# A change to a kernel

A Trainium2 kernel in Tile. Each change is traced through the code before it is run; then its result is given, and at the end why.

## The inputs

From the reference program:

~~~python
kernel_name = 'mk_cond_resid_d2_seqx_r8_4ef627'
~~~

The reference program's inputs, by name, type and shape:

~~~text
x: float32 [64, 32, 512]
itok_B_0_15: int32 [64]
itok_Bx16_0_63: int32 [64, 16]
itok_B_207_1644: int32 [64]
L0_cond_weights: float32 [16, 32, 32]
L1_cond_Wq: float32 [4096, 512]
L1_cond_Wk: float32 [1024, 512]
L1_cond_Wv: float32 [1024, 512]
L1_cond_Wo: float32 [512, 4096]
L1_cond_q_norm_w: float32 [128]
L1_cond_k_norm_w: float32 [128]
L1_cond_k_cache: float32 [64, 32, 8, 128]
L1_cond_v_cache: float32 [64, 32, 8, 128]
~~~

## The kernel

This version passes the check below. Parts that the changes do not touch are left out, as marked.

~~~python
import math
from collections import defaultdict
from contextlib import ExitStack
import numpy as np
import concourse.bass as bass
import concourse.tile as tile
from concourse import mybir
from concourse.masks import make_identity
from concourse._compat import with_exitstack
F32 = mybir.dt.float32
I32 = mybir.dt.int32
AF = mybir.ActivationFunctionType
ALU = mybir.AluOpType
AX = mybir.AxisListType
PSUM = bass.MemoryType.PSUM
DRAM = bass.MemoryType.DRAM
P = 128
B, S, HID = 64, 32, 512
D, HQ, HK = 128, 32, 8
REP = HQ // HK
PAGES, PSIZE, NPP = 64, 32, 16
L = NPP * PSIZE
LK = L + S
NCOND = 16
BT = P // S
NT = B // BT
NHH = 2
GH = HK // NHH
QH = GH * REP
KC = HID // P
VC = L // P
THETA = 10000.0
EPS = 1e-6
SCALE = 1.0 / math.sqrt(D)
NEG = -1e30
PSLOT = P // PSIZE
TWO_PI = 2.0 * math.pi
# ... lines 38 to 40 left out
ROUND = 12582912.0
PI_IN = 3.1415925
RAW = 3
SLABS = 2
KH = 3
KEEP = 2
WARM = 10
TRIG = 2
DEN_LOW, DEN_HIGH = 1e-15, 1e15
# ... lines 50 to 70 left out
):
    nc = tc.nc
    HD = D // 2
    const = ctx.enter_context(tc.tile_pool(name="const", bufs=1))
    dram = ctx.enter_context(tc.tile_pool(name="dram", bufs=1, space=DRAM))
# ... lines 76 to 79 left out
    cond_row = const.tile([1, NT, BT], I32, tag="cond", name="cond_row")
    lens_sb = const.tile([P, NT], I32, tag="lens", name="lens_sb")
    freq = const.tile([P, HD], F32, tag="freq", name="freq")
    norm_w = {}
    for name in ("q", "k"):
        norm_w[name] = const.tile([P, D], F32, tag=f"norm_{name}", name=f"norm_{name}")
    pages_sb = const.tile([B, NPP], I32, tag="pages", name="pages_sb")
    part_i = const.tile([P, 1], I32, tag="part_i", name="part_i")
    nc.gpsimd.iota(part_i, pattern=[[0, 1]], base=0, channel_multiplier=1)
    ident = const.tile([P, P], F32, tag="ident", name="ident")
    make_identity(nc, ident)
    row_i = const.tile([P, 1], I32, tag="row_i", name="row_i")
    nc.vector.tensor_scalar(row_i, part_i, S - 1, None, ALU.bitwise_and)
    row = const.tile([P, 1], F32, tag="row", name="row")
    nc.vector.tensor_copy(row, row_i)
    bds = [const.tile([P, P], F32, tag=f"bd{i}", name=f"bd{i}") for i in range(2)]
    for bd in bds:
        nc.vector.memset(bd, 0.0)
    part = const.tile([P, 1], F32, tag="part", name="part")
    nc.vector.tensor_copy(part, part_i)
    valid = const.tile([P, B, VC], F32, tag="valid", name="valid")
    v_row = const.tile([P, B * VC], I32, tag="v_row", name="v_row")
    pos = const.tile([P, NT], F32, tag="pos", name="pos")
    lens_all = const.tile([P, B], F32, tag="lens_all", name="lens_all")
    half_pi = const.tile([P, 1], F32, tag="half_pi", name="half_pi")
    minus_half = const.tile([P, GH], F32, tag="minus_half", name="minus_half")
    rden = const.tile([P, NT * BT, GH], F32, tag="rden", name="rden")
    counts = const.tile([P, NHH], F32, tag="counts", name="counts")
    def positions():
        nc.vector.memset(half_pi, math.pi / 2)
        nc.vector.memset(minus_half, -0.5)
        nc.vector.tensor_copy(pos, lens_sb)
        nc.vector.tensor_scalar(pos, pos, row, None, ALU.add)
# ... lines 113 to 128 left out
    def sines(trig, tmp):
        _, turns, red = (tmp[:, i, :] for i in range(3))
        nc.scalar.activation(trig[:, 1, :, :].rearrange("p t f -> p (t f)"), red, AF.Sin)
        nc.scalar.activation(turns, red, AF.Abs)
        nc.scalar.activation(
            trig[:, 0, :, :].rearrange("p t f -> p (t f)"),
            turns,
            AF.Sin,
            bias=half_pi,
            scale=-1.0,
        )
    def cached_rows(pages_at, lens_at):
        row2 = const.tile([P, 1], F32, tag="row2", name="row2")
        nc.vector.tensor_scalar(row2, row, float(NHH), None, ALU.mult)
        nc.vector.tensor_scalar(
            v_row, pages_at, float(PSIZE * NHH), row2, ALU.mult, ALU.add
        )
        nc.vector.tensor_copy(lens_all, lens_at)
        for c in range(VC):
            key = const.tile([P, 1], F32, tag=f"key{c}", name=f"key{c}")
            nc.vector.tensor_scalar_add(key, part, float(c * P))
            nc.vector.tensor_scalar(valid[:, :, c], lens_all, key, None, ALU.is_gt)
    def other_half(by):
        nc.gpsimd.tensor_scalar(v_row, v_row, by, None, ALU.add)
    x1t_d = [
        dram.tile([P, KC * P], F32, tag=f"x1t_d{t}", name=f"x1t_d{t}") for t in range(NT)
    ]
    acc_d = [dram.tile([P, HID], F32, tag=f"acc_d{t}", name=f"acc_d{t}") for t in range(NT)]
    rot_d = {
        (t, kind): dram.tile([P, 2 * D], F32, tag=f"rot_d{kind}{t}", name=f"rot_d{kind}{t}")
        for t in range(NT)
        for kind in "qk"
    }
    sums_d = [
        [
            dram.tile([P, 3, 2 * 512], F32, tag=f"sums_d{hh}{k}", name=f"sums_d{hh}{k}")
# ... lines 165 to 168 left out
    heads_d = [
        dram.tile([GH + 1, P, 4 * P], F32, tag=f"heads_d{n}", name=f"heads_d{n}")
        for n in range(NHH * NT)
    ]
    def run(exact):
        with ExitStack() as pools:
            steps_of(exact, pools)
    def steps_of(exact, pools):
        def pool(name, bufs, **kw):
            return pools.enter_context(
                tc.tile_pool(name=f"{name}_{int(exact)}", bufs=bufs, **kw)
            )
        wpool = pool("weights", 1)
        kv = pool("kv", 1 if exact else 2)
        act = pool("act", 2)
        work = pool("work", 2)
        small = pool("small", 4)
        if exact:
# ... lines 187 to 189 left out
            ps_p = pool("ps_p", 2, space=PSUM)
        else:
            ps_s = pool("ps_s", 2, space=PSUM)
            ps_o = pool("ps_o", 2, space=PSUM)
            ps_p = pool("ps_p", BT, space=PSUM)
        uid = f"x{int(exact)}"
        v_bufs = [
            wpool.tile([P, VC, GH, D + 1], F32, tag=f"v{i}", name=f"v{i}_{uid}")
            for i in range(2)
        ]
        vn_bufs = [
            wpool.tile([P, GH, D + 1], F32, tag=f"vn{i}", name=f"vn{i}_{uid}")
            for i in range(2)
        ]
        if exact:
            rows = wpool.tile([P, 4, GH + 1, P], F32, tag="rows", name=f"rows_{uid}")
        q_cols = wpool.tile([P, BT - 1, GH + 1, P], F32, tag="q_cols", name=f"q_cols_{uid}")
        q_last = [
            wpool.tile([P, GH + 1, P], F32, tag=f"q_last{i}", name=f"q_last{i}_{uid}")
# ... lines 209 to 212 left out
        def load_w(kind, hh, g=0, part=slice(0, 4), eng=nc.sync):
            if kind == "q":
                src = wq[:, (hh * QH + g * REP) * D : (hh * QH + (g + 1) * REP) * D]
            elif kind == "o":
                src = wo[(hh * QH + g * REP) * D : (hh * QH + (g + 1) * REP) * D, :]
            else:
                src = (wk if kind == "k" else wv)[:, hh * GH * D : (hh + 1) * GH * D]
            if part.start == 0:
                wt[kind, hh, g] = wpool.tile(
                    [P, 4, 512], F32, tag=f"w{kind}{g}", name=f"w{kind}{g}_{hh}_{uid}"
                )
            t = wt[kind, hh, g]
            if kind == "o" and not exact:
                src = src.rearrange("(h j p) e -> h p j e", h=REP, p=S)
                for h in range(part.start, part.stop):
                    nc.sync.dma_start(t[h * S : (h + 1) * S, :, :], src[h])
                return
            eng.dma_start(t[:, part, :], src.rearrange("(c p) e -> p c e", p=P)[:, part, :])
        def load_parts(which, hh, at):
            if 0 <= at < 2 * len(which):
                kind, g = which[at // 2]
                load_w(kind, hh, g, slice(at % 2 * 2, at % 2 * 2 + 2))
        outputs = [("o", g) for g in range(GH)]
        def conditions(t, kind):
            _, number = nc.values_load_multi_w_load_instructions(
                cond_row[:, t, :],
                engines=[kind],
                min_val=0,
                max_val=NCOND - 1,
                skip_runtime_bounds_check_because="a batch's condition is one of those there are",
            )
            return number
        def load_cond_weights(t, eng=nc.sync, kind=mybir.EngineType.SP):
            number = conditions(t, kind)
            for i in range(BT):
                blk = slice(i * S, (i + 1) * S)
                eng.dma_start(
                    bds[t % 2][blk, blk],
                    w_cond.rearrange("(n s) e -> n s e", s=S)[bass.ds(number[i], 1)].rearrange(
                        "o s e -> (o s) e"
                    ),
                )
        last_k = []
        def load_k(hh, b, first_pages):
            k_raw = kv.tile([P, NPP, GH, PSIZE], F32, tag="k_t", name=f"k_t_{hh}_{b}_{uid}")
            with ExitStack() as order:
                if exact and last_k:
                    order.enter_context(tc.issue_after(last_k[0]))
                _, page = nc.values_load_multi_w_load_instructions(
# ... lines 262 to 267 left out
            def load_page(j):
                ins = nc.sync.dma_start(
                    k_raw[:, j, :, :].rearrange("p g r -> p (g r)"),
                    kt[hh, bass.ds(page[j], 1)].rearrange("o d e -> (o d) e"),
                )
                if exact:
                    r, c = j % BT * PSIZE, j // BT
                    ins = nc.sync.dma_start(
                        v_bufs[b % 2][r : r + PSIZE, c, :, 0:D],
                        vc.rearrange("(p r h) (g d) -> p h r g d", r=PSIZE, h=NHH, g=GH)[
# ... lines 278 to 285 left out
        def fetch(n, c, **place):
            place = place or {"tag": "raw", "bufs": RAW}
            if c == 0 and n == NT * BT:
                other_half(1.0)
            b = n % (NT * BT)
            raw = work.tile([P, GH, D], F32, name=f"raw_{b}_{c}_{uid}", **place)
            nc.gpsimd.indirect_dma_start(
                out=raw.rearrange("p g d -> p (g d)"),
                out_offset=None,
# ... lines 295 to 300 left out
        def mask_v(b, c, raw):
            ok = valid[:, b, c : c + 1]
            nc.scalar.activation(v_bufs[b % 2][:, c, :, 0:D], raw, AF.Copy, scale=ok)
        def mask_ones(b):
            nc.gpsimd.tensor_copy(
                v_bufs[b % 2][:, :, :, D], valid[:, b, :].unsqueeze(2).to_broadcast([P, VC, GH])
            )
        class Step:
            def __init__(self, n):
                self.n, self.hh, self.t = n, n // NT, n % NT
                self.name = f"{n}_{uid}"
                self.pair, self.rows, self.rot = None, {}, {}
        def x1_a(st):
            tag = "sums" if st.n in (2, 3, 5) and not exact else "acc"
            st.acc = work.tile([P, HID], F32, tag=tag, name=f"acc_{st.name}", bufs=2)
            src = acc_d[st.t] if st.hh else x[st.t * P : (st.t + 1) * P, :]
            nc.sync.dma_start(st.acc, src)
        def x1_t(st):
            if st.hh:
                st.x1t = work.tile([P, KC, P], F32, tag="x1t", name=f"x1t_{st.name}", bufs=1)
                nc.sync.dma_start(st.x1t.rearrange("p c q -> p (c q)"), x1t_d[st.t])
        def x1_c(st):
            if st.hh:
                return
            pm = ps_p.tile([P, 512], F32, tag="pp", name=f"pmix_{st.name}")
            nc.tensor.matmul(pm, bds[st.t % 2], st.acc, start=True, stop=True)
            nc.vector.tensor_tensor(st.acc, pm, st.acc, ALU.add)
        def x1_b(st):
            if st.hh:
                return
            pm = ps_p.tile([P, KC, P], F32, tag="pp", name=f"px1t_{st.name}")
            for c in range(KC):
                nc.tensor.transpose(pm[:, c, :], st.acc[:, c * P : (c + 1) * P], ident)
            if st.pair is None:
                st.x1t = work.tile(
                    [P, KC, P], F32, tag="x1t" if exact else "u3", name=f"x1t_{st.name}", bufs=1
                )
            nc.scalar.copy(st.x1t, pm)
            if st.n or exact:
                keep_x1t(st, nc.scalar)
        def keep_x1t(st, eng):
            eng.dma_start(x1t_d[st.t], st.x1t.rearrange("p c q -> p (c q)"))
        def keep_x1(st):
            nc.sync.dma_start(acc_d[st.t], st.acc)
        trigs = {}
        def new_trig(t0):
            trig = spare.get(("trig", t0))
            if trig is None:
                trig = work.tile(
                    [P, 2, TRIG, HD], F32, tag="trig", name=f"trig{t0}_{uid}", bufs=1
                )
            trigs[t0 // TRIG] = trig
            return trigs[t0 // TRIG]
        def rot_tile(st, kind):
            table = work.tile([P, 2, 2, HD], F32, tag="rot", name=f"rot_{kind}_{st.name}", bufs=2)
            st.rot[kind] = table
            return table
        def rot_tables(st, kinds=("q", "k")):
            trig = trigs[st.t // TRIG]
            c, s = trig[:, 0, st.t % TRIG, :], trig[:, 1, st.t % TRIG, :]
            for kind in kinds:
                w, table = norm_w[kind], rot_tile(st, kind)
                w1, w2 = w[:, 0:HD], w[:, HD:D]
                nc.gpsimd.tensor_tensor(table[:, 0, 0, :], w1, c, ALU.mult)
                nc.gpsimd.tensor_tensor(table[:, 0, 1, :], w2, c, ALU.mult)
                nc.vector.scalar_tensor_tensor(
                    table[:, 1, 0, :], w2, -1.0, s, ALU.mult, ALU.mult
                )
                nc.gpsimd.tensor_tensor(table[:, 1, 1, :], w1, s, ALU.mult)
        def keep_rot(st, kind, eng=nc.sync):
            eng.dma_start(rot_d[st.t, kind], st.rot[kind].rearrange("p a e f -> p (a e f)"))
        def load_rot(st, kind):
            nc.sync.dma_start(rot_tile(st, kind).rearrange("p a e f -> p (a e f)"), rot_d[st.t, kind])
        def project(st, w, name):
            pp = ps_p.tile([P, 512], F32, tag="pp", name=name)
            for c in range(KC):
                nc.tensor.matmul(
                    pp, st.x1t[:, c, :], w[:, c, :], start=(c == 0), stop=(c == KC - 1)
                )
            return pp
        def norm_rope(st, pp, name, kind, to=None):
            cw, sw = st.rot[kind][:, 0], st.rot[kind][:, 1]
            p4 = pp.rearrange("p (h e f) -> p h e f", h=4, e=2)
            sq = work.tile([P, 4, D], F32, tag="w2", name=f"sq_{name}", bufs=1)
            nc.scalar.activation(
                sq.rearrange("p h d -> p (h d)"), pp, AF.Square, scale=1.0 / math.sqrt(D)
            )
            ms = small.tile([P, 4], F32, tag="ms", name=f"ms_{name}")
            nc.vector.tensor_reduce(ms, sq, AX.X, ALU.add)
            nc.vector.tensor_scalar_add(ms, ms, EPS)
            rs = small.tile([P, 4], F32, tag="rs", name=f"rs_{name}")
            nc.gpsimd.tensor_tensor(rs, ms, minus_half, ALU.pow)
            r = work.tile([P, 4, 2, HD], F32, tag="w1", name=f"rope_{name}", bufs=1)
            u = work.tile([P, 4, 2, HD], F32, tag="w2", name=f"ropeu_{name}", bufs=1)
            nc.vector.tensor_tensor(
                r.rearrange("p h e f -> p h (e f)"),
                pp.rearrange("p (h d) -> p h d", h=4),
                cw.rearrange("p e f -> p (e f)").unsqueeze(1).to_broadcast([P, 4, D]),
                ALU.mult,
            )
            for e in range(2):
                nc.vector.tensor_tensor(
                    u[:, :, e, :],
                    p4[:, :, 1 - e, :],
                    sw[:, e, :].unsqueeze(1).to_broadcast([P, 4, HD]),
                    ALU.mult,
                )
            nc.vector.tensor_tensor(r, r, u, ALU.add)
            rd = r.rearrange("p h e f -> p h (e f)")
            nc.vector.tensor_tensor(
                rd if to is None else to, rd, rs.unsqueeze(2).to_broadcast([P, 4, D]), ALU.mult
            )
            return rd
        def transposed(rd, name):
            pt = ps_p.tile([P, 4, P], F32, tag="pp", name=f"pt_{name}")
            for h in range(4):
                nc.tensor.transpose(pt[:, h, :], rd[:, h, :], ident)
            return pt
        def columns(st, bt):
            return q_last[st.n % 2] if bt == BT - 1 else q_cols[:, bt]
        kept = []
        def turn_rows(st, i, rd):
            part = work.tile([P, 4, P], F32, tag="slab", name=f"rows{i}_{st.name}", bufs=SLABS)
            nc.vector.transpose(
                part.rearrange("p k (h s) -> p h k s", h=4),
                rd.rearrange("p h (k d) -> p h k d", k=4),
            )
            kept.append(
                lambda: nc.sync.dma_start(
                    heads_d[st.n][i], part.rearrange("p k c -> p (k c)")
                )
            )
        def spread(st, batches):
            src = heads_d[st.n].rearrange("i (b d) (k c) -> b k d i c", b=BT, k=4)
            for bt in batches:
                for k in range(4):
                    nc.sync.dma_start(columns(st, bt)[k * S : (k + 1) * S, :, :], src[bt, k])
        def by_tensor(st):
            return st.n < 2 or exact
        EARLY = {0: "z", 1: "u2", 2: "sums"}
        def finish(st, i, pp, name, kind):
            if by_tensor(st):
                if exact:
                    to = rows[:, :, i, :]
                else:
                    tag = EARLY.get(i, "slab")
                    to = work.tile(
                        [P, 4, P],
                        F32,
                        tag=tag,
                        name=f"rows{i}_{st.name}",
                        bufs={"slab": SLABS, "sums": 2}.get(tag, 1),
                    )
                st.rows[i] = to
                norm_rope(st, pp, name, kind, to)
            else:
                turn_rows(st, i, norm_rope(st, pp, name, kind))
        def to_columns(st, i, copy=nc.scalar.copy):
            pt = transposed(st.rows[i], f"{i}_{st.name}")
            p4 = pt.rearrange("p h (b s) -> p b h s", b=BT)
            n = BT - 1
            copy(q_cols[:, :, i, :].rearrange("p b (h s) -> p b h s", h=4), p4[:, 0:n])
            copy(columns(st, n)[:, i, :].rearrange("p (h s) -> p h s", h=4), p4[:, n])
        def k_a(st):
            name = f"k_{st.name}"
            finish(st, GH, project(st, wt["k", st.hh, 0], f"pp_{name}"), name, "k")
        def k_b(st):
            to_columns(st, GH)
        def v_a(st):
            v_copy(st, v_product(st))
        def v_product(st):
            return project(st, wt["v", st.hh, 0], f"pp_v_{st.name}")
        def new_v(st):
            st.vn = vn_bufs[st.n % 2]
            return st.vn[:, :, 0:D]
        def v_copy(st, pp):
            nc.scalar.copy(new_v(st), pp.rearrange("p (g d) -> p g d", g=GH))
        def q_a(st, g):
            name = f"q_{st.name}_{g}"
            finish(st, g, project(st, wt["q", st.hh, g], f"pp_{name}"), name, "q")
        def q_b(st, g):
            to_columns(st, g)
        SETS = [(("q", 0), ("q", 1)), (("q", 2), ("q", 3)), (("k", 0), ("v", 0))]
        A11, A12, A21, A22, S1, S2, S4 = range(7)
        S3 = A21
        class Pair:
            def __init__(self, m):
                self.both = steps[2 * m], steps[2 * m + 1]
                self.hh, self.name = self.both[0].hh, f"{m}_{uid}"
                for st in self.both:
                    st.pair = self
        def pair_x(pair):
            pair.x = work.tile([P, 7, 2, P], F32, tag="x", name=f"x_{pair.name}", bufs=1)
            for i, st in enumerate(pair.both):
                st.x1t = pair.x[:, 2 * i : 2 * i + 2].rearrange("p a c q -> p (a c) q")
        def load_x(pair):
            for i, st in enumerate(pair.both):
                nc.sync.dma_start(st.x1t.rearrange("p c q -> p (c q)"), x1t_d[st.t])
        def sums_x(pair):
            a = lambda i: pair.x[:, i].rearrange("p c q -> p (c q)")
            nc.vector.tensor_tensor(a(S1), a(A21), a(A22), ALU.add)
            nc.vector.tensor_tensor(a(S2), a(S1), a(A11), ALU.subtract)
            nc.vector.tensor_tensor(a(S4), a(A12), a(S2), ALU.subtract)
            nc.vector.tensor_tensor(a(S3), a(A11), a(A21), ALU.subtract)
        def halves(hh, k):
            w0, w1 = (wt[kind, hh, g] for kind, g in SETS[k])
            flat = lambda w, i: w[:, 2 * i : 2 * i + 2, :].rearrange("p c e -> p (c e)")
            return flat(w0, 0), flat(w0, 1), flat(w1, 0), flat(w1, 1)
        def sums_tile(name):
            return work.tile([P, 2 * 512], F32, tag="sums", name=name, bufs=2)
        made = {}
        def sums_w(hh, k):
            b11, _, b12, b22 = halves(hh, k)
            nc.vector.tensor_tensor(b12, b12, b11, ALU.subtract)
            t2, t3 = (sums_tile(f"t{i}_{hh}{k}") for i in (2, 3))
            nc.vector.tensor_tensor(t2, b22, b12, ALU.subtract)
            nc.vector.tensor_tensor(t3, t2, b11, ALU.subtract)
            made[hh, k] = t2, t3
        def sums_w4(hh, k):
            for i, t in enumerate(made[hh, k]):
                nc.sync.dma_start(sums_d[hh][k][:, i, :], t)
            t2 = made[hh, k][0]
            nc.vector.tensor_tensor(t2, halves(hh, k)[1], t2, ALU.subtract)
            kept.append(lambda: nc.sync.dma_start(sums_d[hh][k][:, 2, :], t2))
            return t2
        def load_sums(pair, k, i):
            t = sums_tile(f"t{i + 2}_{pair.name}_{k}")
            nc.sync.dma_start(t, sums_d[pair.hh][k][:, i, :])
            pair.t[k, i] = t
        def products(pair, k, first):
# ... lines 531 to 534 left out
            def product(bank, i, w, start=False):
                for c in range(2):
                    nc.tensor.matmul(
                        bank,
                        pair.x[:, i, c, :],
                        w[:, c * 512 : (c + 1) * 512],
                        start=start and c == 0,
                        stop=c == 1,
                        skip_group_check=not start,
                    )
            def bank(what):
                return ps_p.tile([P, 512], F32, tag="pp", name=f"{what}_{name}")
            def temp(what):
                return work.tile([P, 512], F32, tag=what, name=f"{what}_{name}", bufs=1)
            def add(to, a, b):
                nc.vector.tensor_tensor(to, a, b, ALU.add)
            def done(st, e, src):
                kind, g = e
                finish(st, g if kind == "q" else GH, src, f"{kind}{g}_{st.name}", kind)
            t = {}
            def p1_p6():
                t[2], t[3] = made[pair.hh, k] if first else (pair.t[k, 0], pair.t[k, 1])
                b11, t["b21"], t[1], t["b22"] = halves(pair.hh, k)
                t["a"], t["b"] = bank("pa"), bank("pb")
                product(t["a"], A11, b11, True)
                t["z"] = temp("z")
                nc.scalar.copy(t["z"], t["a"])
                product(t["b"], S2, t[2], True)
                t["u2"] = temp("u2")
                add(t["u2"], t["b"], t["z"])
                if first:
                    t[4] = sums_w4(pair.hh, k)
            def p5_p2():
                t["c"] = bank("pc")
                product(t["c"], S1, t[1], True)
                product(t["a"], A12, t["b21"])
                done(s0, e0, t["a"])
            def p7():
                product(t["b"], S3, t[3])
                t["u3"] = temp("u3")
                add(t["u3"], t["b"], t["z"])
                if e1[0] == "v":
                    p4 = lambda a: a.rearrange("p (g d) -> p g d", g=GH)
                    add(new_v(s1), p4(t["u3"]), p4(t["c"]))
                else:
                    add(t["u3"], t["c"], t["u3"])
                    done(s1, e1, t["u3"])
            def p4_p3():
                if not first:
                    t[4] = pair.t[k, 2]
                product(t["b"], A22, t[4])
                add(t["z"], t["b"], t["z"])
                product(t["c"], S4, t["b22"])
                if e1[0] == "v":
                    p4 = lambda a: a.rearrange("p (g d) -> p g d", g=GH)
                    add(new_v(s0), p4(t["u2"]), p4(t["c"]))
                else:
                    add(t["u2"], t["c"], t["u2"])
                done(s1, e0, t["z"])
# ... lines 594 to 596 left out
        def out_proj(st, part, halfway=None):
            if part.start == 0:
                st.po = ps_p.tile([P, HID], F32, tag="pp", name=f"pout_{st.name}")
            for i in range(part.start, part.stop):
                if halfway and i == 3 * QH // 4:
                    halfway()
                nc.tensor.matmul(
# ... lines 604 to 608 left out
                )
            if part.stop == QH:
                nc.vector.tensor_tensor(st.acc, st.po, st.acc, ALU.add)
                if exact or st is steps[-1]:
                    store(st)
        def store(st):
            nc.sync.dma_start(
                out[st.t * P : (st.t + 1) * P, :] if st.hh else acc_d[st.t], st.acc
            )
        def reload(st):
            st.acc = work.tile([P, HID], F32, tag="acc", name=f"res_{st.name}", bufs=2)
            nc.sync.dma_start(st.acc, acc_d[st.t])
        def new_ot(st):
            st.ot = act.tile([P, QH, P], F32, tag="ot", name=f"ot_{st.name}", bufs=1)
        class Batch:
            def __init__(self, st, bt, first_pages=NPP):
                self.st, self.bt = st, bt
                self.n = st.n * BT + bt
                self.name = f"{st.name}_{bt}"
                self.b = st.t * BT + bt
                self.k_raw, self.pages_left = load_k(st.hh, self.b, first_pages)
                self.k, self.pr = {}, {}
                self.v_t = v_bufs[self.b % 2]
            def fill(self, c):
                mask_v(self.b, c, raws.pop((self.n, c)))
                if c == 0:
                    mask_ones(self.b)
        def queries(ba, g):
            return columns(ba.st, ba.bt)[:, g, :]
        def head_keys(ba, g, eng=None):
            k = spare.get(("kh", ba.n, g))
            if k is None:
                k = work.tile([P, L], F32, tag="kh", name=f"kh_{ba.name}_{g}", bufs=KH)
            k = k.rearrange("p (j r) -> p j r", r=PSIZE)
            if eng is nc.scalar:
                nc.scalar.copy(k, ba.k_raw[:, :, g, :])
            else:
                last["dve"] = nc.vector.tensor_copy(k, ba.k_raw[:, :, g, :]).ins
            ba.k[g] = k.rearrange("p j r -> p (j r)")
        def scores(ba, g):
            ps = ps_s.tile([P, VC, P], F32, tag="ps", name=f"ps_{ba.name}_{g}")
# ... lines 650 to 658 left out
            if pr is None:
                pr = work.tile([P, VC * P], F32, tag="pr", name=f"pr_{ba.name}_{g}", bufs=2)
# ... lines 661 to 663 left out
        def new_scores(st):
            ps = ps_p.tile([P, GH, P], F32, tag="pp", name=f"psn_{st.name}")
            for g in range(GH):
                for bt in range(BT):
                    own = slice(bt * S, (bt + 1) * S)
                    nc.tensor.matmul(
                        ps[own, g, :],
                        columns(st, bt)[:, GH, g * S : (g + 1) * S],
                        columns(st, bt)[:, g, :],
                        start=True,
                        stop=True,
                    )
            st.pn = work.tile([P, GH, P], F32, tag="pn", name=f"pn_{st.name}", bufs=1)
            nc.scalar.activation(st.pn, ps, AF.Exp, scale=SCALE)
        def new_values(st, g0):
            if g0 == 0:
                st.nv = work.tile(
                    [P, BT, GH, D + 1], F32, tag="nv", name=f"nv_{st.name}", bufs=1
                )
            pv = [
                ps_p.tile([P, 2, D + 1], F32, tag="pp", name=f"pnv_{st.name}_{g0}_{bt}")
                for bt in range(BT)
            ]
            for i in range(2):
                for bt in range(BT):
                    own = slice(bt * S, (bt + 1) * S)
                    nc.tensor.matmul(
                        pv[bt][:, i, :],
                        st.pn[own, g0 + i, :],
                        st.vn[own, g0 + i, :],
                        start=True,
                        stop=True,
# ... lines 696 to 698 left out
        def values(ba, g):
            if g % 2 == 0:
                ba.po = ps_o.tile([P, 2, D + 1], F32, tag="po", name=f"po_{ba.name}_{g}")
# ... lines 702 to 709 left out
            if g == 1:
                ba.o = work.tile(
                    [P, GH, D],
                    F32,
                    tag="pn" if ba.bt in (1, 2) else "o",
                    name=f"o_{ba.name}",
                    bufs=1,
                )
            if g % 2:
                both = slice(g - 1, g + 1)
                t = ba.st.nv[:, ba.bt, both, :]
                nc.vector.tensor_tensor(t, ba.po, t, ALU.add)
# ... lines 722 to 728 left out
                )
        def turn(ba, heads=slice(0, GH)):
            nc.vector.transpose(
                ba.st.ot[:, heads.start * REP : heads.stop * REP, ba.bt * S : (ba.bt + 1) * S],
                ba.o[:, heads, :].rearrange("p g (j d) -> p (g j) d", d=S),
            )
        def exact_batch(ba, key_no):
            st, bt = ba.st, ba.bt
            vn_b = kv.tile([S, GH, D + 1], F32, tag="vn_b", name=f"vn_b_{ba.name}")
            nc.scalar.dma_start(vn_b, st.vn[bt * S : (bt + 1) * S, :, :])
            mask = kv.tile([P, LK], F32, tag="mask", name=f"mask_{ba.name}")
# ... lines 740 to 742 left out
            for g in range(GH):
                name = f"{ba.name}_{g}"
                q = queries(ba, g)
                ps = ps_s.tile([P, LK], F32, tag="ps", name=f"ps_{name}")
# ... lines 747 to 749 left out
                nc.tensor.matmul(
                    ps[:, L:LK],
                    q,
                    columns(st, bt)[:, GH, g * S : (g + 1) * S],
                    start=True,
                    stop=True,
                )
                p = work.tile([P, LK], F32, tag="sm", name=f"sm_{name}")
                nm = small.tile([P, 1], F32, tag="nm", name=f"nm_{name}")
# ... lines 759 to 761 left out
                den = small.tile([P, 1], F32, tag="den", name=f"den_{name}")
                nc.scalar.activation(p, p, AF.Exp, bias=nm, scale=-1.0, accum_out=den)
                rd = small.tile([P, 1], F32, tag="rd", name=f"rd_{name}")
                nc.vector.reciprocal(rd, den)
                nc.vector.tensor_scalar(p, p, rd, None, ALU.mult)
                pt = ps_t.tile([P, VC, P], F32, tag="pt", name=f"ppt_{name}")
                for c in range(VC):
                    nc.tensor.transpose(pt[:, c, :], p[:, c * P : (c + 1) * P], ident)
                po = ps_o.tile([P, 2, P], F32, tag="po", name=f"po_{name}")
                nc.tensor.transpose(po[0:S, 1, :], p[:, L:LK], ident)
                pts = work.tile([P, VC + 1, P], F32, tag="pts", name=f"pts_{name}")
# ... lines 773 to 787 left out
        steps = [Step(n) for n in range(NHH * NT)]
        if not exact:
            nc.scalar.dma_start(cond_row, cond.rearrange("(i s) t -> s t i", s=S)[0:1])
            nc.scalar.dma_start(pages_sb, pages)
            nc.gpsimd.dma_start(norm_w["q"], qn_w.partition_broadcast(P))
            nc.gpsimd.dma_start(norm_w["k"], kn_w.partition_broadcast(P))
        if exact:
            nc.gpsimd.memset(vn_bufs[0], 0.0)
            nc.gpsimd.memset(vn_bufs[1], 0.0)
            key_no = wpool.tile([P, LK], F32, tag="key_no", name="key_no")
            key_no_i = work.tile([P, LK], I32, tag="sm", name="key_no_i")
            nc.gpsimd.iota(key_no_i, pattern=[[1, LK]], base=0, channel_multiplier=0)
            nc.vector.tensor_copy(key_no, key_no_i)
            nc.vector.memset(key_no[:, L:LK], -1e9)
            for st in steps:
                if st.t == 0:
                    load_w("k", st.hh)
                    load_w("v", st.hh)
                    for g in range(GH):
                        load_w("q", st.hh, g)
                        load_w("o", st.hh, g)
                if not st.hh:
                    load_cond_weights(st.t)
                x1_a(st)
# ... lines 812 to 814 left out
                if st.t % TRIG == 0:
                    tmp = work.tile([P, 3, TRIG * HD], F32, tag="w1", name=f"ang_{st.name}", bufs=1)
# ... lines 817 to 826 left out
                for bt in range(BT):
                    exact_batch(Batch(st, bt), key_no)
                out_proj(st, slice(0, QH))
            return
        first, second = steps[0:2]
        x1_a(first)
        w_all = work.tile([S, NCOND, S], F32, tag="pr", name="w_all", bufs=2)
        nc.sync.dma_start(w_all, w_cond.rearrange("(n s) e -> s n e", s=S))
        load_w("q", 0, 0)
        load_w("q", 0, 1)
        nc.scalar.dma_start(lens_sb, lens)
        nc.scalar.dma_start(freq, inv_freq.partition_broadcast(P))
        load_w("k", 0, eng=nc.gpsimd)
        early = work.tile([P, 7 * 2 * P], F32, tag="x", name="early", bufs=1)
        spare["kh", 0, GH - 1], spare["pr", 0, 2] = early[:, 0:512], early[:, 512:1024]
# ... lines 842 to 845 left out
        nc.scalar.dma_start(lens_at, lens_row.partition_broadcast(P))
        load_w("q", 0, 2, eng=nc.gpsimd)
        batch = Batch(first, 0)
        load_w("v", 0)
        x1_a(second)
        def keep_warm(n):
            warm = ps_p.tile([P, P], F32, tag="pp", name="warm")
            for _ in range(n):
                nc.tensor.matmul(warm, ident, ident, start=True, stop=True)
        keep_warm(WARM)
        number = conditions(0, mybir.EngineType.DVE)
        for i in range(BT):
            blk = slice(i * S, (i + 1) * S)
            nc.vector.tensor_copy(
                bds[0][blk, blk], w_all[:, bass.ds(number[i], 1), :].rearrange("p o e -> p (o e)")
# ... lines 861 to 866 left out
        trig = work.tile([P, 3, TRIG * HD], F32, tag="w1", name="trig0", bufs=1)
# ... lines 868 to 876 left out
        trig = work.tile([P, 3, TRIG * HD], F32, tag="w1", name="trig1", bufs=1)
# ... lines 878 to 880 left out
        table = small.tile([P, 1], F32, tag="rs", name="table")
# ... lines 882 to 885 left out
        fetch(0, 2)
        keep_x1t(first, nc.gpsimd)
        for kind in "qk":
            keep_rot(first, kind, nc.gpsimd)
        q_a(first, 1)
        fetch(0, RAW, tag="pn", bufs=1)
# ... lines 892 to 896 left out
        head_keys(batch, 2, nc.scalar)
        head_keys(batch, 3, nc.scalar)
        scores(batch, 0)
        for part in (0, 1, 2):
            load_parts(outputs, 0, part)
        after = Batch(first, 2)
        new = v_product(first)
        q_b(first, 1)
        for c in (0, 1):
            batch.fill(c)
            fetch(1, c)
        v_copy(first, new)
        x1_c(second)
        batch.fill(2)
        fetch(1, 2)
        batch.fill(3)
        scores(batch, 1)
        values(batch, 0)
        q_a(first, 3)
        q_b(first, 2)
        x1_b(second)
        head_keys(later, 0, nc.scalar)
        head_keys(later, 1, nc.scalar)
        rot_tables(second)
        k_a(second)
        q_b(first, 3)
        scores(batch, 2)
        scores(batch, 3)
        new_scores(first)
        scores(later, 0)
        new_values(first, 0)
        values(batch, 1)
        values(batch, 2)
        new_values(first, 2)
        for c in range(VC):
            later.fill(c)
            fetch(1 + (c + RAW) // VC, (c + RAW) % VC)
        head_keys(later, 2)
        head_keys(later, 3)
        opening.close()
        pairs = [Pair(m) for m in range(2, NHH * NT // 2)]
        for pair in pairs:
            pair.t = {}
        plan = defaultdict(list)
        def at(n, slot, *work_of):
            plan[n, slot].extend(work_of)
        def classic(st, n, v_at):
            at(n, 2, lambda: rot_tables(st))
            at(n, 3, lambda: k_a(st))
            for kind in "qk":
                at(n, 3, lambda kind=kind: kept.append(lambda: keep_rot(st, kind)))
            for g in range(GH):
                at(n, 4 + g, lambda g=g: q_a(st, g))
            at(n, v_at, lambda: v_a(st))
        def input_of(st, n, load, weights, mix, turned_at):
            at(weights[0], weights[1], lambda: load_cond_weights(st.t))
            at(load[0], load[1], lambda: x1_a(st))
            at(n, mix, lambda: x1_c(st))
            at(n, turned_at, lambda: x1_b(st), lambda: kept.append(lambda: keep_x1(st)))
        def set_of(pair, k, n, slots, first):
            for slot, work_of in zip(slots, products(pair, k, first)):
                at(n, slot, work_of)
        def spread_of(st, some, rest):
            at(st.n - 1, some, lambda: spread(st, (0, 1, 3)))
            at(st.n - 1, rest, lambda: spread(st, (2,)))
        def angles_of(m, n, slot):
            def angles():
                tmp = work.tile([P, 3, TRIG * HD], F32, tag="w1", name=f"ang{m}", bufs=1)
                with tc.issue_after(last["dve"]), tc.issue_after(last["act"]):
                    reduced(m * TRIG, tmp)
                    sines(new_trig(m * TRIG), tmp)
            at(n, slot, angles)
        def tables_of(pair, kind, n, slot):
            for i, st in enumerate(pair.both):
                if st.hh:
                    at(n, slot, lambda st=st: load_rot(st, kind))
                else:
                    at(n, slot + i, lambda st=st: rot_tables(st, kind))
                    at(n, slot + i, lambda st=st: kept.append(lambda: keep_rot(st, kind)))
        by_vector = nc.vector.tensor_copy
        for kind in "qk":
            at(0, 5, lambda kind=kind: keep_rot(second, kind))
        for g in range(GH):
            at(0, 4 + g, lambda g=g: q_a(second, g))
        at(0, 12, lambda: to_columns(second, GH), lambda: to_columns(second, 0, by_vector))
        at(0, 13, lambda: v_a(second), lambda: to_columns(second, 1, by_vector))
        at(
            0,
            14,
            lambda: to_columns(second, 2, by_vector),
            lambda: to_columns(second, 3, by_vector),
        )
        input_of(steps[2], 0, (-1, 0), (-1, 0), 14, 15)
        classic(steps[2], 1, 13)
        input_of(steps[3], 1, (1, 11), (1, 6), 14, 15)
        classic(steps[3], 2, 8)
        spread_of(steps[2], 9, 11)
        spread_of(steps[3], 10, 12)
        for pair in pairs:
            s0, s1 = pair.both
            n = s0.n - 2
            early, half_first = n == 2, s0.n == NT
            if early:
                at(2, 3, lambda pair=pair: pair_x(pair))
                input_of(s0, 2, (1, 15), (1, 15), 4, 5)
                input_of(s1, 2, (2, 4), (2, 2), 6, 7)
                at(2, 8, lambda pair=pair: sums_x(pair))
                angles_of(2, 1, 9)
                tables_of(pair, "q", 2, 8)
                tables_of(pair, "k", 3, 7)
            elif not pair.hh:
                at(n - 1, 12, lambda pair=pair: pair_x(pair))
                input_of(s0, n - 1, (n - 1, 9), (n - 1, 6), 12, 13)
                input_of(s1, n - 1, (n - 1, 12), (n - 1, 7), 14, 15)
                at(n, 1, lambda pair=pair: sums_x(pair))
                angles_of(s0.n // 2, n - 1, 9)
                tables_of(pair, "q", n, 1)
                tables_of(pair, "k", n + 1, 2)
            else:
                at(
                    n - 1,
                    10 if n < NT else 10,
                    lambda pair=pair: pair_x(pair),
                    lambda pair=pair: load_x(pair),
                )
                at(n - 1, 13, lambda pair=pair: sums_x(pair))
                tables_of(pair, "q", n - 1, 11)
                tables_of(pair, "k", n + 1, 2)
            if early:
                where = [(0, 2, (10, 11, 12, 14)), (1, 3, (4, 5, 6, 8)), (2, 3, (9, 10, 11, 12))]
            else:
                where = [
                    (0, n, (4, 5, 6, 8)),
# ... lines 1030 to 1032 left out
            for k, m, slots in where:
                fresh = early or half_first
                set_of(pair, k, m, slots, fresh)
                if fresh:
                    at(m, slots[0] - 2, lambda pair=pair, k=k: sums_w(pair.hh, k))
                else:
                    at(m, slots[0] - 2, lambda pair=pair, k=k: load_sums(pair, k, 0))
                    at(m, slots[0] - 1, lambda pair=pair, k=k: load_sums(pair, k, 1))
# ... lines 1041 to 1046 left out
        for j in range(4):
            g, i = 2 + j // 2, j % 2
            at(NT - 4 + (j > 0), 15 if j == 0 else j - 1, lambda g=g, i=i: load_parts([("q", g)], 1, i))
            kind = "kv"[j // 2]
            at(NT - 3, 9 + j, lambda kind=kind, i=i: load_parts([(kind, 0)], 1, i))
        def count(hh):
            rd = rden.rearrange("p n g -> p (n g)")
            good = work.tile([P, NT * BT * GH], F32, tag="w1", name=f"good{hh}", bufs=1)
            nc.vector.tensor_scalar(good, rd, DEN_LOW, None, ALU.is_ge)
            nc.vector.scalar_tensor_tensor(good, rd, DEN_HIGH, good, ALU.is_le, ALU.mult)
            nc.vector.tensor_reduce(counts[:, hh : hh + 1], good, AX.X, ALU.add)
# ... lines 1058 to 1062 left out
        def next_values():
            ba, c = unfilled.pop(0)
            with tc.issue_after(last["act"]):
                ba.fill(c)
            n, c = ba.n + (c + RAW) // VC, (c + RAW) % VC
            if n < NHH * NT * BT:
                fetch(n, c)
        x1_a(steps[2])
        load_cond_weights(2)
        for part in (3, 4, 5):
            load_parts(outputs, 0, part)
        second_outputs = {
            (0, 10): (0,),
            (1, 2): (1,),
            (1, 4): (2,),
            (1, 5): (3, 4),
            (1, 6): (5, 6),
            (1, 7): (7,),
        }
        for st in steps:
            for bt in range(0 if st.n else 1, BT):
                this, after = batch, None
                n = st.n * BT + bt + 2
                if n < NHH * NT * BT:
                    after = Batch(steps[n // BT], n % BT, NPP // 2 if bt == BT - 1 else NPP)
                    unfilled += [(after, c) for c in range(VC)]
                for g in range(GH):
                    slot = bt * GH + g
                    if st.n or slot > GH:
                        scores(this, g)
                    if slot == 0:
                        new_scores(st)
                    if slot in (1, 3):
                        new_values(st, slot - 1)
                    if slot < GH and valued is not None:
                        values(*valued)
                    while stores and stores[0][0] <= st.n * BT * GH + slot:
                        stores.pop(0)[1]()
                    for piece in plan.get((st.n, slot), ()):
                        piece()
                    stores += [(st.n * BT * GH + slot + KEEP, keep) for keep in kept]
                    kept.clear()
                    if slot == 3 and st.n > 2:
                        reload(steps[st.n - 1])
                    if slot in (8, 9) and st.n:
                        out_proj(steps[st.n - 1], slice((slot - 8) * QH // 2, (slot - 7) * QH // 2))
                    if slot == 9:
                        if st.n:
                            new_ot(st)
                        for ba in turned:
                            turn(ba)
                        turned = []
                    if slot == 10 and st.n:
                        store(steps[st.n - 1])
                    if slot == 13:
                        for load in after.pages_left if after else ():
                            load()
                    if slot == 1 and st.n == NT:
                        count(0)
                    if st.n == 1 and slot in (4, 5):
                        load_parts(outputs, 0, slot + 2)
                    for part in second_outputs.get((st.n - NT, slot), ()):
                        load_parts(outputs, 1, part)
                    if slot == 10 and st is steps[-1]:
                        reload(st)
                    for _ in range({1: 0, GH: 2}.get(slot, 1)):
                        if unfilled and (g or unfilled[0][0] is this):
                            next_values()
                    if slot >= GH and valued is not None:
                        values(*valued)
                    valued = this, g
                    if g == 1 and bt != 1:
                        for ba in turned:
                            turn(ba)
                        turned = []
                    while copied <= min(this.n * GH + g + KH, NHH * NT * BT * GH - 1):
                        head_keys(this if copied // GH == this.n else later, copied % GH)
                        copied += 1
                turned.append(this)
                batch, later = later, after
        turn(turned[0], slice(0, 2))
        values(*valued)
        turn(turned[0], slice(2, GH))
        def in_range():
            count(NHH - 1)
            ones = small.tile([P, 1], F32, tag="rs", name="ones")
            nc.vector.memset(ones, 1.0)
            total = small.tile([P, 1], F32, tag="ms", name="total")
            nc.vector.tensor_reduce(total, counts, AX.X, ALU.add)
            pc = ps_p.tile([1, 1], F32, tag="pp", name="pcount")
            nc.tensor.matmul(pc, total, ones, start=True, stop=True)
            nc.vector.tensor_scalar(
                redo, pc, float(P * NHH * NT * BT * GH), None, ALU.not_equal
            )
        out_proj(steps[-1], slice(0, QH), in_range)
    redo = const.tile([1, 1], I32, tag="redo", name="redo")
    run(False)
    whole.close()
    again = nc.values_load(redo[0:1, 0:1])
    with tc.If(again > 0):
        run(True)
def _laid_out(i):
    c = np.ascontiguousarray
    by_token = lambda a: c(np.repeat(a, S).reshape(NT, P).T)
    bt = i["itok_Bx16_0_63"]
# ... lines 1168 to 1189 left out
def kernel(**inputs):
# ... lines 1191 to 1194 left out
    for name, a in _laid_out({k: np.asarray(v) for k, v in inputs.items()}).items():
        arrays[f"in_{name}_dram"] = a
        args.append(
            nc.dram_tensor(
# ... lines 1199 to 1201 left out
    args.append(nc.dram_tensor("out_0_dram", (B * S, HID), F32, kind="ExternalOutput").ap())
# ... lines 1203 to 1207 left out
~~~

## The check

Each version is built for the chip and then run in the instruction-level simulator with its race detector on. The run must end, and the outputs must be finite and agree with the reference within bounds. A version can fail by a data race, a semaphore race, a deadlock, NaN or inf, wrong values, a read of memory that it has not written, or a refusal by the build. The simulator fills memory that was never written with NaN and refuses most reads of bytes that still belong to an earlier tile. Tile gives a tile its slot at its first write; tiles of one tag take their slots in the order in which the code first writes them, while other ready work may be reordered; a deadlock over slots is found when the kernel is built. The race detector takes semaphore waits and drains, with what follows from them, as order. Queue order serves between TensorE's matmuls and transposes, except in the row-tile case below; on another engine it does not order a compute instruction's write after an earlier compute instruction's read, whatever the distance. It also counts as data races, when nothing orders them, two engines on one PSUM bank and 32-partition quadrant, reads included; two matmuls from different row tiles of one tiling mode into one bank and quadrant; and two Pool instructions in which different Q7 cores both read or both write the same 16 partitions, the cores being counted from each operand's start partition. A wait on an engine's compute instruction covers its earlier compute instructions. Most reads of SBUF or PSUM bytes last written under another tensor's name are refused, padding included.

## Change 1, to the kernel above

~~~diff
--- before.py
+++ after.py
@@ -425,16 +425,15 @@
                 part.rearrange("p k (h s) -> p h k s", h=4),
                 rd.rearrange("p h (k d) -> p h k d", k=4),
             )
-            kept.append(
-                lambda: nc.sync.dma_start(
-                    heads_d[st.n][i], part.rearrange("p k c -> p (k c)")
-                )
-            )
+            nc.gpsimd.dma_start(heads_d[st.n][i], part.rearrange("p k c -> p (k c)"))
         def spread(st, batches):
-            src = heads_d[st.n].rearrange("i (b d) (k c) -> b k d i c", b=BT, k=4)
-            for bt in batches:
-                for k in range(4):
-                    nc.sync.dma_start(columns(st, bt)[k * S : (k + 1) * S, :, :], src[bt, k])
+            src = heads_d[st.n].rearrange("i (b d) (k c) -> k d b i c", b=BT, k=4)
+            for k in range(4):
+                own = slice(k * S, (k + 1) * S)
+                if not isinstance(batches, slice):
+                    nc.sync.dma_start(columns(st, BT - 1)[own, :, :], src[k, :, BT - 1])
+                else:
+                    nc.sync.dma_start(q_cols[own, batches], src[k, :, batches])
         def by_tensor(st):
             return st.n < 2 or exact
         EARLY = {0: "z", 1: "u2", 2: "sums"}
@@ -944,7 +943,7 @@
             at(n, 2, lambda: rot_tables(st))
             at(n, 3, lambda: k_a(st))
             for kind in "qk":
-                at(n, 3, lambda kind=kind: kept.append(lambda: keep_rot(st, kind)))
+                at(n, 3, lambda kind=kind: keep_rot(st, kind, nc.gpsimd))
             for g in range(GH):
                 at(n, 4 + g, lambda g=g: q_a(st, g))
             at(n, v_at, lambda: v_a(st))
@@ -957,8 +956,9 @@
             for slot, work_of in zip(slots, products(pair, k, first)):
                 at(n, slot, work_of)
         def spread_of(st, some, rest):
-            at(st.n - 1, some, lambda: spread(st, (0, 1, 3)))
-            at(st.n - 1, rest, lambda: spread(st, (2,)))
+            at(st.n - 1, some, lambda: spread(st, slice(0, 2)))
+            at(st.n - 1, some, lambda: spread(st, (BT - 1,)))
+            at(st.n - 1, rest, lambda: spread(st, slice(2, 3)))
         def angles_of(m, n, slot):
             def angles():
                 tmp = work.tile([P, 3, TRIG * HD], F32, tag="w1", name=f"ang{m}", bufs=1)
@@ -972,7 +972,7 @@
                     at(n, slot, lambda st=st: load_rot(st, kind))
                 else:
                     at(n, slot + i, lambda st=st: rot_tables(st, kind))
-                    at(n, slot + i, lambda st=st: kept.append(lambda: keep_rot(st, kind)))
+                    at(n, slot + i, lambda st=st: keep_rot(st, kind, nc.gpsimd))
         by_vector = nc.vector.tensor_copy
         for kind in "qk":
             at(0, 5, lambda kind=kind: keep_rot(second, kind))
@@ -1112,7 +1112,7 @@
                         for ba in turned:
                             turn(ba)
                         turned = []
-                    if slot == 10 and st.n:
+                    if slot == 12 and st.n:
                         store(steps[st.n - 1])
                     if slot == 13:
                         for load in after.pages_left if after else ():
~~~

### Trace

1. The hunks in order.
- `turn_rows`: the store of a `slab` tile to `heads_d[st.n][i]` moves from the sync queue, deferred through `kept`, to the Pool queue at once.
- `spread`: the source view becomes `k d b i c`. There is one DMA per `k` for a slice of batches into `q_cols`, or one per `k` into `q_last`.
- `classic`: `keep_rot` goes to Pool at once.
- `spread_of`: three calls replace two, in the same slots `some` and `rest`.
- `tables_of`: `keep_rot` goes to Pool at once.
- Main loop: `store(steps[st.n - 1])` moves from slot 10 to slot 12. It touches tag `acc` (bufs 2), `acc_d` and `out`.

2. `turn_rows`: does the store still read finished data? `nc.vector.transpose(part..., rd...)` writes `part`, and `nc.gpsimd.dma_start(heads_d[st.n][i], part.rearrange("p k c -> p (k c)"))` reads it. Both sides are [128, 512] fp32. Program order is write then read, and Tile sets the semaphore between DVE and the Pool-issued DMA. There is no cast and no transpose, so any queue is legal. The DRAM tile's later reader is `spread`. The old deferral of KEEP = 2 slots only made the write later, so the immediate form is traced earlier and cannot fall behind a `spread` that it preceded before.

3. Can the `slab` ring (SLABS = 2) block now? Rows i = 0, 1, 2 of one step take slots 0, 1, 0. The third transpose waits for the DMA of row 0. That DMA waits for transpose 0, and the Pool instructions before it include the `pow` of `norm_rope`, whose `ms` comes from DVE work traced earlier. Row 4 behaves alike: it waits for the DMA of row 2. Every wait goes to something earlier in the trace, so no cycle forms. The Pool queue being in order adds only edges from an earlier issue to a later one, and the `issue_after` blocks of the non-exact path name ACT and DVE instructions, not this DMA.

4. Does DVE starve the Pool's descriptor writing for good? The Trainium skill's SBUF page says SWDGE descriptor generation is held only while a 2-port DVE instruction lasts. That costs time, not correctness.

5. `spread`, by numbers. `heads_d[n]` is [5, 128, 512], with element strides 65536, 512, 1. With b = 4, d = 32, k = 4, c = 128, the view `k d b i c` has strides 128, 512, 16384, 65536, 1.
- `src[k, :, BT - 1]` is [32, 5, 128]. The target `columns(st, 3)[own, :, :]` is `q_last[st.n % 2]` on 32 partitions, [32, 5, 128].
- `src[k, :, 0:2]` is [32, 2, 5, 128], and the target `q_cols[own, 0:2]` is [32, 2, 5, 128].
- `src[k, :, 2:3]` is [32, 1, 5, 128] against `q_cols[own, 2:3]`.
- Element check for k = 1, d = 7, b = 1, i = 4, c = 9: row 1·32+7 = 39, column 128+9 = 137. The old `src[1, 1]` at [7, 4, 9] gives the same row 39, column 137, and the same partition 39 of `q_cols[:, 1, 4, 9]`. The values agree.

6. Is the four-dimension copy legal? The DRAM side of `slice(0, 2)` is [512,32], [16384,2], [65536,5], [1,128]. These strides do not merge, since 65536·5 is not 16384. The SBUF side is contiguous after the partition: 1280 elements. The partition is dim 0 only and the later steps stay inside the row, as the skill's DMA rule asks. Descriptors are 512-byte runs, 320 per DMA, far below 65,535 per engine. The printed passing copies have at most three dimensions, so this shape has no precedent on the page. The Trainium skill does not say that a plain copy is limited to three; its DMA page names a 4-D shape variant only for another path. This remains a build risk.

7. Are the old queries still needed when overwritten? For n = 2, `spread_of(steps[2], 9, 11)` runs in step 1. At slot 9, bt = 2 and g = 1, so the readers of `q_cols[:, 0]` and `[:, 1]` are traced in slots 0 to 7, and `new_scores` in slot 0. At slot 11, `scores(this, 3)` of bt = 2 is traced before the plan's pieces, so batch 2 is finished. Batch 3 reads the other `q_last`, since n % 2 differs. The slots match the old code, and Tile orders write after read by regions. The `isinstance(batches, slice)` test sends `(BT - 1,)` to `q_last` and slices to `q_cols`; batches 0, 1, 2, 3 are each covered once.

8. Does a spread read `heads_d` before all five rows are stored? For step 2, `classic` makes k at (1,3) and q at slots 4 to 7. The stores are now traced in the same slots, and `spread` comes at 9. For step 3 the slots are (2,3) to (2,7), with `spread` at 10. For pairs, part of the schedule is left out (1030 to 1032, 1041 to 1046). Moving the stores earlier cannot create an unwritten read there.

9. `keep_rot` in `classic`: at slot 2 `rot_tables(st)` fills `st.rot["q"]` and `["k"]`, and the slot 3 pieces are `k_a` and then both keeps. Tag `rot` has bufs 2, and both tables are live then. In `tables_of` the keep follows its own `rot_tables` in slot+i, with `st=st` bound and `kind` a parameter. `load_rot` reads `rot_d` only for steps of the second half, much later. Reading earlier can release a table sooner only where the keep is its last reader, as for `k` in `classic`.

10. Store at slot 12 and tag `acc`. Step 3: `reload(steps[2])` at slot 3 takes one buffer, and `x1_a(steps[6])` at (3,9) the other. At (3,12) the plan runs `x1_a(steps[7])`, a third tile, traced before the store of `steps[2].acc` in that same slot. Does this deadlock? The new load waits for the release of `steps[2].acc`. That release needs `store`, which needs only `out_proj` and its add from slots 8 and 9. The store is not a first write of an `acc` tile, so the per-tag order does not hold it, and other ready work may go ahead of the blocked load. `x1_c(steps[7])` at slot 14 waits for the load, and nothing the store needs lies behind it. The wait resolves.

11. Is `st.acc` still the right tile at slot 12? In step 31, `reload(st)` at slot 10 sets `steps[31].acc`, while the store reads `steps[30].acc`: two tiles, two buffers. In step 1, the tiles of steps 0 and 1 hold `acc`, `x1_a(steps[4])` comes at slot 15, and `store(steps[0])` at 12 precedes it. `acc_d[t]`, stored at step t+1 slot 12, is next read at step NT+t+1 slot 3, sixteen steps later, except t = 15, which is read at step 31 slot 10.

12. Weighing. No data race, stale read or slot cycle follows from the printed lines. The riskiest new access is the `q_cols[own, batches]` write with its four-dimensional source. Its shape and index are closed by `"i (b d) (k c) -> k d b i c"`; the remaining doubt is a builder limit on dimensions. Second is the `acc` wait at (3,12), closed by the store's independence from that load. The forecast is a pass, with a build refusal the leading alternative.

Verdict before the run: it passes the check (chance of passing: 66 in 100).

### Result

The version deadlocked.

~~~text
DeadlockException: Deadlock detected!
Tile rot_k_6_x0_4971 (needed by I-4972, InstTensorTensor from kernel.py::364) is waiting for a slot of tag 'rot' of pool 'work_0' (bufs=2); all of that tag's slots are held by rot_q_6_x0_4123, rot_q_7_x0_4147.
Tile acc_7_x0_3882 (needed by I-3883, InstDMACopy from kernel.py::317) is waiting for a slot of tag 'acc' of pool 'work_0' (bufs=2); all of that tag's slots are held by acc_6_x0_3698, res_2_x0_3311.
Tile kh_4_x0_0_2_3997 (needed by I-3998, InstTensorCopy from kernel.py::645) is waiting for a slot of tag 'kh' of pool 'work_0' (bufs=3); all of that tag's slots are held by kh_3_x0_3_3_3897, kh_4_x0_0_0_3941, kh_4_x0_0_1_3970.
Tile raw_17_1_x0_3988 (needed by I-3991, InstDMACopy from kernel.py::292) is waiting for a slot of tag 'raw' of pool 'work_0' (bufs=3); all of that tag's slots are held by raw_16_2_x0_3886, raw_16_3_x0_3931, raw_17_0_x0_3958.
If the tiles on a line above must be live at the same time, raise bufs= for their tag or give some of them another tag.
  line 1203, in kernel: with tile.TileContext(nc) as tc:
~~~

## Trying a fix

The `acc` line is the root. `acc_7_x0` is `x1_a(steps[7])`, planned at (3, 12); both buffers are held by `res_2_x0`, taken by `reload(steps[2])` at (3, 3), and `acc_6_x0`, loaded at (3, 9). `res_2_x0` is free only after `store(steps[2])`, which the change moved to slot 12, behind that slot's plan pieces. Step 10 saw this wait but let the store pass the blocked load. Both are sync DMAs, and the build shows no such escape; `keep_x1(steps[6])`, which frees `acc_6_x0`, comes later still, at (3, 15). The `kh`, `raw` and `rot` waits are likely consequences, as `x1_c(steps[7])` at slot 14 lacks its input. One mend is to trace the store before slot 12. Slot 11 does this for every pair loaded at slots 9 and 12 and keeps a delay.

~~~diff
--- before.py
+++ after.py
@@ -1113,5 +1113,5 @@
                             turn(ba)
                         turned = []
-                    if slot == 12 and st.n:
+                    if slot == 11 and st.n:
                         store(steps[st.n - 1])
                     if slot == 13:
~~~

At slot 11 the store of `res_2_x0` precedes the load of `acc_7_x0`, so that load waits only for earlier work. No printed `acc` tile other than one of `sums` tag is loaded at slot 11, and no space is added. Step 31 reloads its own tile at slot 10 beside step 30's, two buffers in all. The remaining risk is a second fault among the immediate Pool stores or the merged `spread` copies, which the deadlock kept from running. Chance of passing: 77 in 100.

The patched version was refused by the build.

~~~text
ValueError: Unable to balance aps with more than 3 dims for APs q_cols_x0_226 and heads_d2_167 with shapes [32, 10, 1, 128] and [32, 2, 5, 128]; aps [[1920, 32], [128, 10], [1, 1], [1, 128]] and [[512, 32], [16384, 2], [65536, 5], [1, 128]]
  Generated at kernel.py:436
  line 1203, in kernel: with tile.TileContext(nc) as tc:
~~~

### A second try, on top of the first

The first try's deadlock is gone, and a fault that it hid now shows: the build refuses the merged copy of `spread`. For `slice(0, 2)`, `src[k, :, batches]` has steps 512, 16384, 65536 and 1 with counts 32, 2, 5 and 128. Two batches of 5 rows merge into 10 only on the `q_cols` side; in `heads_d` 65536 times 5 is not 16384, so four dimensions remain, and the message allows three. This is the build risk that step 6 left open. The change's two-batch slice set it off. A repair can give each copy one batch: `src[k, :, bt]` is [32, 5, 128], as for `q_last` in the other branch. A loop in the slice branch serves both `slice(0, 2)` and `slice(2, 3)`; the view, the branches and the three calls of `spread_of` stay.

~~~diff
--- before.py
+++ after.py
@@ -434,5 +434,6 @@
                     nc.sync.dma_start(columns(st, BT - 1)[own, :, :], src[k, :, BT - 1])
                 else:
-                    nc.sync.dma_start(q_cols[own, batches], src[k, :, batches])
+                    for bt in range(batches.start, batches.stop):
+                        nc.sync.dma_start(q_cols[own, bt], src[k, :, bt])
         def by_tensor(st):
             return st.n < 2 or exact
~~~

Each copy now moves 32 by 5 by 128 elements with three dimensions on both sides, the shape the passing kernel used, and covers batches 0, 1 and 2 once each. The count returns to four copies per batch. No tile or space is added. What remains is the Pool queue's immediate stores, whose readers are traced later, and any wait in left-out lines; the build reached no new deadlock report in the last run, which favours a pass. Chance of passing: 85 in 100.

The patched version passed the check.

The run confirms that both patches together pass the simulator's check; the patched version was not run on a chip. They cure the `acc` deadlock and the refused copy. Given up are one slot of the store's delay and the two-batch copy into `q_cols`; the view, the Pool stores and the split calls stay. Another place for the first mend would be slot 12, with the store before the plan's pieces; no run tested it. The refusal names the two-batch copy, so no run shows whether the one-batch `slice(2, 3)` copy needed the loop. Part of the plan is left out, so that no other `acc` tile is first written near the moved store rests on the passing run, not on the printed lines.

## Why change 1 failed

The rule that decides the deadlock, that a tile takes its slot at its first write and so needs a free one then, comes from the check's text and the message. Before the change, slot 10 put the store ahead of that first write. That the blocked load keeps the store behind it on the sync queue is likely; the message names holders and waiters, not this pair.

The second rule comes from the refusal: both sides of a copy must be balanced within three dimensions, after the steps that merge are merged. One batch per copy protected the kernel before the change.

On a chip. The build stops while the instructions are being ordered, so no program exists and nothing reaches a chip.

The trace in hindsight. Step 10 went wrong. It found the exact collision and then went from "other ready work may go ahead of the blocked load" to "The wait resolves". That took the leave to reorder as holding for these two sync DMAs.

Step 3 gave the useful test for the `slab` ring: every wait pointed to something earlier in the trace. Applied in step 10, that test fails, because the load waits for a release traced after it. Step 3's row numbers are themselves off: `classic` makes row 4 first, through `k_a`, and a pair's products mix the rows of two steps. Its conclusion that each wait points backwards does not depend on them.

Step 12 repeated the error of step 10 in saying that no slot cycle follows and that the `acc` wait is "closed by the store's independence from that load". Its doubt about the four-dimensional `q_cols` copy was sound: once the deadlock was gone, the build refused that copy. Step 6 had the steps that do not merge and left the limit open, so the forecast of a pass rested on two faults not being there.

To carry over. When a store that frees a tile is moved later, list the first writes of that tag between its old and new place, including plan pieces traced before it in the same slot. With all `bufs` held, a load waiting on a store traced after it on the same queue should be treated as a deadlock where `manual_schedule` keeps that queue in the written order. When copies are merged, count the dimensions that remain on each side after merging, and keep them to three.
